# A change to a kernel

A Trainium2 kernel in raw Bass. Each change is traced through the code before it is run; then its result is given, and at the end why.

## The inputs

From the reference program:

~~~python
kernel_name = 'mk_vit_tower_postln_d4_tok_img256_r4_822c09'
~~~

The reference program's inputs, by name, type and shape:

~~~text
x: float32 [16, 3, 96, 96]
L0_tok_W: float32 [64, 768]
L0_tok_b: float32 [64]
L0_attn_ln_w: float32 [64]
L0_attn_ln_b: float32 [64]
L0_attn_Wu: float32 [64, 128]
L0_attn_bu: float32 [128]
L0_attn_Wv: float32 [64, 128]
L0_attn_bv: float32 [128]
L0_attn_Wbase: float32 [64, 128]
L0_attn_bbase: float32 [128]
L0_attn_q_w: float32 [1, 128]
L0_attn_q_b: float32 [1, 128]
L0_attn_k_w: float32 [1, 128]
L0_attn_k_b: float32 [1, 128]
L0_attn_w_rel: float32 [2047]
L0_attn_Wo: float32 [128, 64]
L0_attn_bo: float32 [64]
L0_ffn_gate_w: float32 [64, 8]
L0_ffn_gate_b: float32 [8]
L0_ffn_w1: float32 [8, 64, 256]
L0_ffn_b1: float32 [8, 256]
L0_ffn_w2: float32 [8, 256, 64]
L0_ffn_b2: float32 [8, 64]
L1_attn_nu_log: float32 [64]
L1_attn_theta_log: float32 [64]
L1_attn_gamma_log: float32 [64]
L1_attn_B_re: float32 [64, 64]
L1_attn_B_im: float32 [64, 64]
L1_attn_C_re: float32 [64, 64]
L1_attn_C_im: float32 [64, 64]
L1_ffn_router_w: float32 [8, 64]
L1_ffn_w1: float32 [8, 64, 64]
L1_ffn_b1: float32 [8, 64]
L1_ffn_w2: float32 [8, 64, 64]
L1_ffn_b2: float32 [8, 64]
L2_attn_Wq: float32 [64, 64]
L2_attn_Wk: float32 [64, 64]
L2_attn_Wv: float32 [64, 64]
L2_attn_Wo: float32 [64, 64]
L2_ffn_gamma: float32 [64]
L2_ffn_beta: float32 [64]
L2_ffn_Wr: float32 [64, 8]
L2_ffn_br: float32 [8]
L2_ffn_W1: float32 [8, 64, 128]
L2_ffn_b1: float32 [8, 128]
L2_ffn_W2: float32 [8, 128, 64]
L2_ffn_b2: float32 [8, 64]
L3_attn_W: float32 [64, 64]
L3_ffn_W1: float32 [64, 256]
L3_ffn_b1: float32 [256]
L3_ffn_Wg: float32 [256, 8]
L3_ffn_bg: float32 [8]
L3_ffn_Wd: float32 [8, 256, 64]
L3_ffn_bd: float32 [8, 64]
~~~

## The kernel

This version passes the check below. Parts that the changes do not touch are left out, as marked.

~~~python
from contextlib import ExitStack
import numpy as np
import concourse.bass as bass
from concourse import mybir
ALU = mybir.AluOpType
ACT = mybir.ActivationFunctionType
AX = mybir.AxisListType.X
F32 = mybir.dt.float32
BF16 = mybir.dt.bfloat16
I32 = mybir.dt.int32
P = 128
IMAGES, SIDE, PATCH, CHANNELS = 16, 96, 16, 3
POS = (SIDE // PATCH) ** 2
TOK = IMAGES * POS
D = 64
HALF = TOK // 2
TT, NT = 96, HALF // 96
PER = IMAGES // 2
IN_K = CHANNELS * PATCH * PATCH // P
E = 8
CAP = -(-5 * TOK // (4 * E))
# ... lines 22 to 24 left out
QT = 5
LAST, HALF_KEYS = QT - 1, POS // 2
SCORE_UNITS = [(j, g) for j in (0, 1) for g in range(j + 1)] + [(LAST, s) for s in range(3)] \
    + [(j, g) for j in (2, 3) for g in range(j + 1)]
FT = 5
NEG = -1.0e30
EPS = 1e-5
FMAX = 3.4028234e38
PI = float(np.pi)
WIDTHS = [
    ("tok_w", IN_K * D), ("tok_b_row", P), ("bv_row", P), ("ln_w", 1), ("ln_b", 1),
    ("nu", 1), ("theta", 1), ("gamma_log", 1),
# ... lines 37 to 43 stand in the diff
    ("router_w", 2 * E), ("b1_1", E // 2), ("w1_1", E // 2 * P),
    ("wq2", P), ("wk", P), ("wv2", D),
# ... lines 46 to 53 left out
WCOLS = _at
# ... lines 55 to 68 stand in the diff
    BOFF[_name] = (_at, _at + _w)
# ... lines 70 to 91 stand in the diff
        S = {n: ctx.enter_context(nc.semaphore(n)) for n in SEMS}
        X = sb("patch_sb", [P, IN_K, TOK])
# ... lines 94 to 96 left out
        SL = sb("selectors", [P, SEL1 + SEL2], BF16)
        def w(name, rows=P, r0=0):
            a, b = OFF[name]
            return WT[r0:r0 + rows, a:b]
        def c(name, rows=P, r0=0):
            a, b = COFF[name]
            return CT[r0:r0 + rows, a:b]
        def cb(name, rows=P, r0=0):
            a, b = BOFF[name]
            return BT[r0:r0 + rows, a:b]
        HP = sb("h", [P, HALF])
        XN = sb("xn", [P, HALF])
        XC = sb("centred", [P, HALF])
# ... lines 110 to 112 left out
        RS = sb("rstd", [TT, 4 * NT])
        eps = sb("eps", [P, 2])
        ones = sb("ones", [P, HALF])
        csum = sb("row_sums", [P, 32])
        U, B1, B2 = (sb(n, [P, TOK]) for n in ("u_sb", "base_sb", "base_sw_sb"))
        V = sb("v_sb", [P, 8, P])
        RT = sb("rope_tables", [P, 4, POS])
        QP, QS, KP, KS = (sb(n, [P, TOK]) for n in ("qp", "qs", "kp", "ks"))
        QF, KF = sb("q_rot", [P, TOK]), sb("k_rot", [P, TOK])
        ST, KT = sb("s_biased", [P, 8, POS]), sb("kernel_T", [P, 8, POS])
        UC = sb("u_ctx", [P, TOK])
        lg = sb("logits_sb", [P, 2 * NT, E])
        ex = sb("exp_sb", [P, 2 * NT, E])
        t8 = [sb(f"gate_tmp{i}", [P, 2 * NT, E]) for i in range(4)]
        m6 = [sb(f"gate_col{i}", [P, 2 * NT]) for i in range(6)]
        ohb = sb("onehot_bf", [TT, 2 * NT, E], BF16)
        comb = sb("combine", [P, 2 * NT, E])
        comb3 = sb("combine_parts", [TT, 2 * NT, 4 * E], BF16)
# ... lines 131 to 133 left out
        idle_in = sb("idle_operand", [P, 512], BF16)
# ... lines 135 to 143 stand in the diff
        tt1, tt2 = sb("lru_t1", [P, POS]), sb("lru_t2", [P, POS])
        Cin, Sin, Cout, Sout = (sb(n, [P, POS]) for n in ("rot_in_c", "rot_in_s", "rot_out_c", "rot_out_s"))
        rr = sb("decay", [P, TOK])
# ... lines 147 to 172 left out
        ET = sb("probs3_T", [POS, 8, P])
# ... lines 174 to 180 stand in the diff
        def pieces3(q):
            return ((0, D // 2), (D // 2, D)) if q >= FT - 2 else ((0, D),)
        def y3(q, a, b):
            bank = (4, 0, 1, 2, 3)[q] if a == 0 else {FT - 2: G + 1, FT - 1: MB}[q]
            return PS[0:64 if q == 0 else P, bank, 0:(b - a) * E]
        LT = sb("logits3_T", [P, P + 64])
        R = sb("residual", [P, FT, D])
# ... lines 188 to 190 left out
        PS = ctx.enter_context(nc.psum_tensor("ps", [P, 8, 512], F32))
        ZA, ZB, G, YB, MB = 0, 2, 4, 6, 7
        def two(bank, rows=P, r0=0):
            return PS[r0:r0 + rows, bank:bank + 2, 0:HALF]
        def flat2(bank, n, rows=P):
# ... lines 196 to 198 left out
        psY = PS[:, YB, 0:HALF]
        psVar = PS[0:TT, G, 0:2 * NT]
        psBC = PS[:, G + 1, 0:HALF]
        psBC2 = PS[:, G, 0:HALF]
        psL = PS[0:TT, MB, 0:2 * NT * E].rearrange("p (i e) -> p i e", e=E)
        psN = PS[0:TT, MB, 64:64 + 2 * NT * E].rearrange("p (i e) -> p i e", e=E)
        psCT = PS[0:8 * E, MB, 128:128 + HALF // 2].bitcast(BF16)
        def cols(t):
            return slice(t * TT, (t + 1) * TT)
        psQ = PS[:, ZB:ZB + 2, 0:320].rearrange("p h (j r) -> p h j r", j=QT)
        def slots(x):
            return x[:, :].rearrange("p (j h r) -> p h j r", j=QT, h=2)
        def key_rows(engine, part, h):
            at = 64 + part * IMAGES + h * PER
            engine.dma_start(KB[at:at + PER, :], kp3[:, part, h * NT * D:(h + 1) * NT * D]).then_inc(S["k_bcast"], 16)
# ... lines 214 to 217 left out
        def rows(h):
# ... lines 219 to 229 stand in the diff
            def load(group, sem):
                a, b = OFF[GROUPS[group][0]][0], OFF[GROUPS[group][1]][1]
                sp.dma_start(WT[:, a:b], weights[:, a:b]).then_inc(S[sem], 16)
            load("tok", "tok_w")
            for k in range(IN_K):
                sp.dma_start(X[:, k, :], patches[k]).then_inc(S[f"patch{k}"], 16)
            sp.dma_start(CT[:, :], consts).then_inc(S["const"], 16)
            load("a0", "w_a0")
# ... lines 238 to 243 stand in the diff
            load("r1", "w_r1")
            sp.dma_start(KB[112:120, :], maskk).then_inc(S["maskk"], 16)
            sp.wait_ge(S["zero3"], 3)
            sp.dma_start(BR[0:65:32, :], bias3).then_inc(S["bias3"], 16)
            for g in ("r2", "r3"):
                load(g, "w_" + g)
            for part in range(3):
                sp.wait_ge(S["k_parts"], part + 1)
                key_rows(sp, part, 0)
            for q in range(FT):
                if q < FT - 1:
                    sp.wait_ge(S["out_act"], q + 1)
                else:
                    sp.wait_ge(S["out_dve"], 1)
# ... lines 258 to 261 left out
                else:
                    at = ((q - 1) // 2) * HALF + ((q - 1) % 2) * P
                    sp.dma_start(out[at:at + P, :], O[:, q, :]).then_inc(S["stored"], 16)
            sp.wait_ge(S["stored"], 6 * 16)
        @block.gpsimd
        def _(pool):
            steps = [0]
            def link(ins):
                steps[0] += 1
# ... lines 271 to 277 stand in the diff
                     (REP[:, 1:QT, :, :], NEG), (REP[:, 0, :, 0:8], 3 * NEG), (REP[:, 0, :, 8:SPAD], NEG), (ss[:, :], 1.0)]
# ... lines 279 to 295 left out
            for n, (table, name) in enumerate((("rope_c", "k_w"), ("rope_s", "k_w_sw"), ("rope_c", "k_b"), ("rope_s", "k_b_sw"))):
# ... lines 297 to 303 stand in the diff
            link(pool.tensor_scalar(tt1[:, 0:1], par[:, 6:7], par[:, 6:7], -2.0, ALU.mult, ALU.mult))
            link(pool.tensor_scalar(ck[:, 1:2], tt1[:, 0:1], 1.0, None, ALU.add))
            known = 1
            while known < POS - 1:
# ... lines 308 to 316 left out
                link(pool.tensor_tensor(sk[:, new], sk[:, new], tt2[:, 0:n], ALU.add))
                known += n
            pool.tensor_scalar(Cin[:, :], ck[:, :], par[:, 3:4], None, ALU.mult).then_inc(S["lru_tab"], 1)
# ... lines 320 to 325 stand in the diff
                             cb("id2", 64).unsqueeze(1).to_broadcast([64, POS, D])).then_inc(S["idrep"], 1)
            pool.wait_ge(S["idrep"], 1)
            pool.tensor_copy(QB[64:120, :], cb("selk", 56, 64)).then_inc(S["idrep"], 1)
# ... lines 329 to 331 left out
            for a, b, keys in CUT:
                pool.wait_ge(S["topped"], b * HEADS)
                pool.tensor_tensor(SE[:, a:b, :, 0:keys].rearrange("p j h s -> p (j h) s"),
                                   SC[:, a:b, :, 0:keys].rearrange("p j h s -> p (j h) s"),
                                   top[:, a:b, :, 0].rearrange("p j h -> p (j h)").unsqueeze(2)
                                   .to_broadcast([P, (b - a) * HEADS, keys]), ALU.subtract).then_inc(S["sub2"], 1)
# ... lines 338 to 354 left out
        def _(pe):
            mm = pe.matmul
            def idle(n, bank):
                for _ in range(n):
                    mm(PS[:, bank, :], idle_in[:, 0:P], idle_in[:, :], start=True, stop=True)
# ... lines 360 to 366 left out
            def broadcast(dst, at):
                for t in range(NT):
                    for h in range(2):
                        last = mm(dst[rows(h), cols(t)], RS[:, at + 2 * t + h:at + 2 * t + h + 1].to_broadcast([TT, D]),
# ... lines 371 to 377 stand in the diff
                idle(2, bank)
            def residual(name, stop=False):
                mm(psY, c(name), HP[:, :], start=True, stop=stop, skip_group_check=True)
            def logits(n, src, weight):
                for t in range(NT):
# ... lines 383 to 392 stand in the diff
                        pe.wait_ge(S["act_out"], BASE[n] + ch - 1)
                    for h in range(2):
                        last = mm(PS[:, z + h, 0:HALF], w1[rows(h), ch, :], src[rows(h), :], start=True, stop=True)
                    last.then_inc(S["z_done"], 1)
                def gate(g, bank, after=None):
                    if after is not None:
                        pe.wait_ge(S["gated"], BASE[n] + after + 1)
                    for h in range(2):
                        last = mm(PS[:, bank + h, 0:HALF], sel[:, g, h, :], CT3[:, :], start=True, stop=True)
                    last.then_inc(S["gates"], 1)
                def down(ch):
                    pe.wait_ge(S["gated"], BASE[n] + ch + 1)
                    for h in range(2):
                        last = mm(PS[rows(h), YB, 0:HALF], w2[:, ch, :], HG[:, ch % GRING, h, :],
# ... lines 407 to 463 stand in the diff
                    bias2(False)
                    pe.wait_ge(S["act_out"], BASE[1] + 4)
# ... lines 466 to 469 left out
                else:
# ... lines 471 to 473 left out
                    pe.wait_ge(S["hp"], 6)
                    residual("ident")
                    pe.wait_ge(S["act_out"], BASE[2] + 7)
# ... lines 477 to 479 left out
                    pe.wait_ge(S["act_out"], BASE[2] + 8)
# ... lines 481 to 486 left out
                    down(3)
                    gate(6, ZB, 3)
# ... lines 489 to 494 stand in the diff
            pe.wait_ge(S["tok_w"], 16)
# ... lines 496 to 562 left out
            variance(1)
# ... lines 564 to 577 stand in the diff
            spread(2)
            pe.wait_ge(S["w_r1"], 16)
            pe.wait_ge(S["hp"], 3)
# ... lines 581 to 788 left out
        def _(act):
            steps = [0]
            def link(ins):
                steps[0] += 1
                ins.then_inc(S["act_step"], 1)
                act.wait_ge(S["act_step"], steps[0])
# ... lines 795 to 809 left out
            def hidden(n, func, chunk):
                for ch in chunk:
                    at = BASE[n] + ch
                    act.wait_ge(S["z_done"], at + 1)
                    if at >= RING:
                        act.wait_ge(S["gated"], at - RING + 1)
                    act.activation(HR[:, at % RING, :, :], two(ZA if ch % 2 == 0 else ZB), func,
                                   bias=w(f"b1_{n}")[:, ch:ch + 1]).then_inc(S["act_out"], 1)
# ... lines 818 to 831 left out
            act.activation(halves(B1[:, :]), two(ZA), ACT.Silu, bias=w("bbase")).then_inc(S["silu_base"], 1)
            act.wait_ge(S["proj_base_sw"], 1)
            act.activation(halves(B2[:, :]), two(G), ACT.Silu, bias=w("bbase_sw")).then_inc(S["silu_base"], 1)
# ... lines 835 to 841 left out
            act.wait_ge(S["proj_u"], 1)
# ... lines 843 to 854 stand in the diff
            act.wait_ge(S["w_r1"], 16)
            act.wait_ge(S["exp_in"], 2)
            act.activation(m6[2][0:TT, :], m6[1][0:TT, :], ACT.Tanh, scale=0.5).then_inc(S["exp_out"], 1)
# ... lines 858 to 865 left out
            act.activation(q2b[:, :], qres[0:64, :], ACT.Copy).then_inc(S["q_mid"], 1)
            act.activation(QA[64:128, :], qres[64:128, :], ACT.Copy).then_inc(S["q_low"], 1)
# ... lines 868 to 954 left out
        def _(dve):
            steps = [0]
            def step(ins):
                steps[0] += 1
                ins.then_inc(S["dve_step"], 1)
            def sync():
                dve.wait_ge(S["dve_step"], steps[0])
            def link(ins):
                step(ins)
                sync()
# ... lines 965 to 969 left out
            def variance(k):
                dve.wait_ge(S["sq"], k + 1)
                if k == 4:
                    dve.tensor_copy(in_strips(XC[:, :]), strips(psY)).then_inc(S["xc"], 1)
                else:
                    dve.tensor_copy(XC[:, :], psY).then_inc(S["xc"], 1)
                dve.wait_ge(S["sd"], k + 1 if k < 5 else k + 2)
                n = 4 * NT if k == 5 else 2 * NT
                dve.reciprocal(RS[:, 0:n], SD[0:TT, 0:n]).then_inc(S["rs"], 1)
            def normalise(k, dst, sem, spread=psBC):
                dve.wait_ge(S["bc"], k + 1 if k < 5 else k + 2)
                dve.tensor_tensor(dst, XC[:, :], spread, ALU.mult).then_inc(S[sem], 1)
            def col(x, p, n):
                return x[0:p, 0:n].unsqueeze(2).to_broadcast([p, n, E])
            def t_(x, p, n):
                return x[0:p, 0:n, :]
            def top_first(dst, score, best, tmp, mxi, p, n):
                link(dve.tensor_tensor(t_(tmp, p, n), t_(score, p, n), col(best, p, n), ALU.is_equal))
# ... lines 988 to 1002 stand in the diff
            def top2(n):
                p, k = TT, 2 * NT
                best, kept, first = t8[2], t8[3], t8[1]
# ... lines 1006 to 1008 left out
                dve.tensor_tensor(m6[1][0:p, :], best[0:p, :, 1], best[0:p, :, 0], ALU.subtract).then_inc(S["exp_in"], 1)
# ... lines 1010 to 1034 left out
                dve.tensor_tensor(comb3[:, :, E:4 * E].rearrange("p i (a e) -> p i a e", a=3),
                                  t_(best, p, k).unsqueeze(2).to_broadcast([p, k, 3, E]),
                                  tparts[:, :, :].rearrange("p a i -> p i a").unsqueeze(3).to_broadcast([p, k, 3, E]),
# ... lines 1038 to 1050 stand in the diff
            dve.memset(SL[:, :], 0.0).then_inc(S["rows_zero"], 1)
            dve.memset(CT3[:, :], 0.0).then_inc(S["rows_zero"], 1)
            dve.memset(CTF[:, :], 0.0).then_inc(S["rows_zero"], 1)
            dve.memset(comb3[:, :, 3 * E:4 * E], 0.0).then_inc(S["rows_zero"], 1)
# ... lines 1055 to 1065 left out
            dve.wait_ge(S["hp"], 1)
# ... lines 1067 to 1106 left out
            dve.scalar_tensor_tensor(cen, csum[:, 0:cen_n].unsqueeze(2).to_broadcast([P, cen_n, D]), -1.0 / D, cen,
                                     ALU.mult, ALU.add).then_inc(S["cen_c"], 1)
            def router(n, scaled):
                p, k = TT, 2 * NT
                dve.wait_ge(S["logits"], n + 1)
                if scaled is not None:
                    dve.wait_ge(S["rs"], scaled + 1)
# ... lines 1114 to 1117 left out
                if n == 2:
                    link(dve.tensor_tensor(lg[0:p, :, :], psL, RS[:, 2 * NT:4 * NT].unsqueeze(2).to_broadcast([p, k, E]),
                                           ALU.mult))
                    link(dve.tensor_tensor(lg[0:p, :, :], lg[0:p, :, :],
                                           BRC[:, :].unsqueeze(1).to_broadcast([p, k, E]), ALU.add))
            def in_order(x):
# ... lines 1124 to 1156 stand in the diff
            def by_image(ap):
# ... lines 1158 to 1183 left out
            dve.tensor_tensor(strips(HP[:, :]), in_strips(XC[:, :]), in_strips(psBC), ALU.mult).then_inc(S["hp"], 1)
# ... lines 1185 to 1327 left out
def _constants():
    cst = np.zeros((P, CCOLS), np.float32)
    bcs = np.zeros((P, BCOLS), np.float32)
    def put(dst, off, name, a, r0=0):
        s, e = off[name]
        dst[r0:r0 + a.shape[0], s:e] = a.reshape(a.shape[0], -1)
# ... lines 1334 to 1340 left out
    ang = (freq[:, None] * np.arange(POS)[None, :])
    put(cst, COFF, "rope_c", np.concatenate([np.cos(ang), np.cos(ang)]))
# ... lines 1343 to 1351 stand in the diff
    hit = (np.arange(IMAGES)[:, None] == image) & real
    diag = np.arange(8)[:, None] == own
# ... lines 1354 to 1356 left out
    put(bcs, BOFF, "selk", np.tile(hit, (3, 1)).astype(np.float32), 64)
# ... lines 1358 to 1366 left out
    sels = np.concatenate([sel1.reshape(8 * E, -1), sel2.reshape(8 * E, -1)], 1)
    bf = mybir.dt.np(BF16)
    return cst, bcs.astype(bf), sels.astype(bf), np.ascontiguousarray(mask).astype(bf)
def _pack(i):
    pk = np.zeros((P, WCOLS), np.float32)
    def put(name, a, r0=0):
        s, e = OFF[name]
        pk[r0:r0 + a.shape[0], s:e] = a.reshape(a.shape[0], -1)
    def col(name, a):
        put(name, a.reshape(-1, 1))
    def both(name, a):
        put(name, a)
        put(name, a, 64)
# ... lines 1380 to 1384 left out
    def over(name, a):
        put(name, np.tile(a.reshape(1, -1), (P, 1)))
# ... lines 1387 to 1389 left out
    put("tok_b_row", np.tile(i["L0_tok_b"], 2).reshape(1, -1))
# ... lines 1391 to 1406 left out
    at = np.arange(POS)
    both("bias_rel", i["L0_attn_w_rel"][MPE - 1 + at[:, None] - at[None, :]])
    put("Wo", i["L0_attn_Wo"])
    put("bo_row", np.tile(i["L0_attn_bo"], 2).reshape(1, -1))
    def parts(name, b2):
# ... lines 1412 to 1420 stand in the diff
    put("lru_c2", np.concatenate([ci, cr]))
    put("w2_1", i["L1_ffn_w2"].reshape(E // 2, P, D).transpose(1, 0, 2))
# ... lines 1423 to 1443 left out
    both("w1_3", i["L3_ffn_W1"])
    put("Wg", i["L3_ffn_Wg"].reshape(2, P, E).transpose(1, 0, 2))
# ... lines 1446 to 1451 stand in the diff
    i = {k: np.asarray(v) for k, v in inputs.items()}
    side = SIDE // PATCH
    x = i["x"].reshape(IMAGES, CHANNELS, side, PATCH, side, PATCH).transpose(1, 3, 5, 0, 2, 4)
    cst, bcs, sels, mask = _constants()
    arrays = {
        "patches": np.ascontiguousarray(x.reshape(IN_K, P, TOK)),
        "weights": _pack(i),
        "consts": cst,
# ... lines 1460 to 1465 stand in the diff
    args = [nc.dram_tensor(n, a.shape, mybir.dt.from_np(a.dtype), kind="ExternalInput").ap()
            for n, a in arrays.items()]
    scratch = nc.dram_tensor("k_scratch", (3, TOK, D), BF16, kind="Internal").ap()
# ... lines 1469 to 1472 left out
~~~

## The check

Each version is built for the chip and then run in the instruction-level simulator with its race detector on. The run must end, and the outputs must be finite and agree with the reference within bounds. A version can fail by a data race, a semaphore race, a deadlock, NaN or inf, wrong values, a read of memory that it has not written, or a refusal by the build. The simulator fills memory that was never written with NaN and refuses most reads of bytes that still belong to an earlier tile.

## Change 1, to the kernel above

~~~diff
--- before.py
+++ after.py
@@ -37,7 +37,7 @@
     ("bu", 1), ("bbase", 1), ("bbase_sw", 1),
     ("q_w", 1), ("q_b", 1), ("q_w_sw", 1), ("q_b_sw", 1), ("k_w", 1), ("k_b", 1), ("k_w_sw", 1), ("k_b_sw", 1),
     ("Wu", P), ("Wbase", P), ("Wbase_sw", P), ("Wv", P), ("bias_rel", POS), ("Wo", D), ("bo_row", P),
-    ("gate_w", 2 * E), ("gb0", E), ("b1_0", 2 * E), ("b2_0", P), ("w1_0", 2 * E * P),
+    ("gate_w", 2 * E), ("gb0", E), ("w1_0", E * P),
     ("w2_0", 2 * E * D),
     ("lru_c1", D), ("lru_c2", D), ("w2_1", E // 2 * D), ("b2_1", P), ("wo2", P), ("w2_2", E * D), ("b2_2", P),
     ("lru_b1", P), ("lru_b2", P),
@@ -55,14 +55,14 @@
 GROUPS = {"tok": ("tok_w", "gamma_log"), "a0": ("bu", "bo_row"), "f0": ("gate_w", "w1_0"), "f0b": ("w2_0", "w2_0"),
           "cen": ("lru_c1", "b2_2"), "r1": ("lru_b1", "w1_1"), "r2": ("wq2", "w1_2"), "r3": ("W3", "Wd")}
 CONST_WIDTHS = [("ident", P), ("ident2", P), ("centre", P), ("mean", 2), ("rope_c", POS), ("rope_s", POS), ("sign", 1),
-                ("first", E)]
+                ("first", E), ("slot_id", E)]
 COFF = {}
 _at = 0
 for _name, _w in CONST_WIDTHS:
     COFF[_name] = (_at, _at + _w)
     _at += _w
 CCOLS = _at
-BCONST_WIDTHS = [("ones_tri", 2 * TT), ("ident", P), ("id2", D), ("selk", (QT + 1) * P)]
+BCONST_WIDTHS = [("ones_tri", 2 * TT), ("ident", P), ("id2", D), ("selk", (QT + 1) * P), ("slot_base", 2 * NT * E)]
 BOFF = {}
 _at = 0
 for _name, _w in BCONST_WIDTHS:
@@ -70,22 +70,28 @@
     _at += _w
 BCOLS = _at
 SEL1, SEL2 = 2 * E * P, E * P
+SLOT_STEP = 1024
+SAT = 3.3895313892515355e38
+LIMIT_A = 2.0 ** -64
+LIMIT_B = 0.5 * (1 + 2.0 ** -20) * 2.0 ** 64 / SAT
 SEMS = """tok_w const bconst sels maskk patch0 patch1 patch2 patch3 patch4 patch5
 w_a0 w_f0 w_f0b w_cen w_r1 w_r2 w_r3
 zero3 rows_c wo_c cen_c wr_gam wr_bet_mm wr_bet rows_zero still topped replaced filled idrep
+iota0 rows0 x0_t x0_ready slot slot_b slot_in disp_dve disp_pool xd_done xd_in z0 h0_dve h0_act ys_done ys_in
+put_dve put_pool gate0 gate0_b gate0_in back
 acc sq xc var sd rs bc hp xn
 dve_step act_step pool_step
 lru_exp lru_ang lru_sin lru_tab
 proj_base proj_base_sw proj_v proj_u silu_base silu_v silu_u rope_tab rope_in q_ready k_ready qk_done kern_ready ctx_done uc_ready
 logits exp_in exp_out onehot counted comb_split comb_turned comb_t ctf_ready gates z_done act_out gated y_done
-guard_read guarded
+guarded
 lru_u lru_w
 k_done q_done v2_done q_hi q_rest q_mid q_low q_parts k_parts k_bcast v2_ready score_mm score_red late_keys late_keys_in top_in top_out top_sum sub2 exp2_out norm2
 prob2 prob2_t prob2_copied ctx2_done ctx2_ready
 x3_done x3_ready s3_done h3_t h3_copied exp3_in exp3_out p3_ready p3_t p3_copied0 p3_copied1
 h3_ready y3_done comb3_done wd_c logits3_T logits3_in bias3 bias3_c bias3_split hres hres_in tile3 ss
 out_act out_dve stored""".split()
-def tower(nc, patches, weights, consts, bconsts, sels, maskk, bias3, scratch, out):
+def tower(nc, patches, weights, consts, bconsts, sels, maskk, iota, rows0, bias3, scratch, out):
     with ExitStack() as ctx:
         def sb(name, shape, dt=F32):
             return ctx.enter_context(nc.sbuf_tensor(name, shape, dt))
@@ -135,9 +141,23 @@
         RING, GRING = 8, 4
         HR = sb("hidden", [P, RING, 2, HALF])
         HG = sb("hidden_gated", [P, GRING, 2, HALF])
-        RY = sb("guard_y", [P, HALF])
+        DT = HR[0:CAP, :, :, :]
+        IN_X, SLOTS = 4, E * CAP
+        x_flat, g_flat = X[:, :, :].rearrange("p k t -> p (k t)"), HG[:, :, :, :].rearrange("p g h n -> p (g h n)")
+        DS = [x_flat[0:TT, i * SLOTS:(i + 1) * SLOTS] for i in range(IN_X)] \
+            + [g_flat[0:TT, i * SLOTS:(i + 1) * SLOTS] for i in range(2 * NT - IN_X)]
+        IO = sb("slot_iota", [TT, SLOTS])
+        BR0 = sb("bias0_rows", [33, E * D])
+        XK = sb("x0_tok", [TT, 2 * NT, D])
+        slot = sb("slot_of_token", [TT, 2 * NT])
+        SLB = KP[:, :].rearrange("p (h n) -> p h n", h=2)
+        XD = sb("x0_slots", [P, SLOTS // 2])
+        HD = [[x[:, 0:4 * CAP] for x in pair] for pair in ((U, B1), (B2, UC))]
+        YP, YN = (x[0:CAP, 0:E * D].rearrange("p (s f) -> p s f", s=2) for x in (KS, QP))
+        YS = QF[0:CAP, 0:E * D].rearrange("p (e d) -> p e d", d=D)
+        PB = QS[:, 0:HALF]
+        RY, RX = sb("guard_y", [P, HALF]), sb("limits_y", [P, HALF])
         nf = sb("nonfinite", [P, HALF], I32)
-        np_, nm = sb("plus_inf", [P, HALF]), sb("minus_inf", [P, HALF])
         par = sb("lru_par", [P, 8])
         kint = sb("lru_turns", [P, 1], I32)
         ck, sk = sb("lru_cos", [P, POS]), sb("lru_sin_sb", [P, POS])
@@ -174,7 +194,7 @@
         HB = sb("h_by_image", [POS, PER, P])
         HH = HR[:, 0:2, :, :].rearrange("p c h n -> p c (h n)")
         BR = sb("bias3_rows", [65, E * D])
-        BT3, BR3 = sb("bias3_bf", [65, E * D], BF16), sb("bias3_rest", [65, E * D])
+        BT3, BR3 = sb("bias3_bf", [65, E * D], BF16), KF[0:65, 0:E * D]
         BD3 = sb("bias3_parts", [65, E * D], BF16)
         one3 = sb("ones_bf", [65, P], BF16)
         YM = X[:, :, :].rearrange("p k t -> p (k t)")[:, 0:FT * (E + 1) * D].rearrange("p (i d e) -> p i d e", e=E + 1, d=D)
@@ -219,11 +239,24 @@
             return slice(h * 64, h * 64 + 64)
         def img(b):
             return (b % 2) * 64, b // 2
-        FFN = {0: (2 * E, lambda ch: ch // 2), 1: (E // 2, lambda ch: ch), 2: (E, lambda ch: ch)}
-        BASE = {0: 0, 1: 2 * E, 2: 2 * E + E // 2}
-        GBASE = {0: 0, 1: E, 2: E + E // 2}
-        CHUNKS = 2 * E + E // 2 + E
-        GATE_AT = {0: [G] * (2 * E - 4) + [ZA] * 2 + [ZB] * 2, 1: [G, ZA, ZB, G], 2: [G, ZA, G, ZB, ZA, G, ZB, ZA]}
+        FFN = {1: E // 2, 2: E}
+        BASE = {1: 0, 2: E // 2}
+        CHUNKS = E // 2 + E
+        GATE_AT = {1: [G, ZA, ZB, G], 2: [G, ZA, G, ZB, ZA, G, ZB, ZA]}
+        PUT_DVE, PUT_POOL = [0, 1, 4, 3, 6], [5, 2, 7]
+        POOL_TILE = 2 * NT - 1
+        def putter(e):
+            return ("put_dve", PUT_DVE.index(e) + 1) if e in PUT_DVE else ("put_pool", PUT_POOL.index(e) + 1)
+        def staged(x):
+            return x.rearrange("p (g s f) -> p s g f", g=2, s=2)
+        psD = PS[:, G, 0:SLOTS // 2]
+        psS = [PS[0:CAP, bank, 0:4 * D] for bank in (MB, G + 1)]
+        psBack = PS[:, G, 0:HALF]
+        def token_ids():
+            return SLB[0:CAP, :, :].rearrange("p h n -> p (h n)")
+        def put_rows(engine, e):
+            return engine.tensor_scalar(DT[:, e, :, :].rearrange("p h n -> p (h n)"), token_ids(),
+                                        c("slot_id", CAP)[:, e:e + 1], None, ALU.is_equal)
         block = ctx.enter_context(nc.Block())
         @block.sync
         def _(sp):
@@ -238,6 +271,9 @@
             load("cen", "w_cen")
             load("f0", "w_f0")
             sp.dma_start(BT[:, :], bconsts).then_inc(S["bconst"], 16)
+            sp.dma_start(IO[:, :], iota).then_inc(S["iota0"], 16)
+            sp.dma_start(BR0[0:4, :], rows0[0:4, :]).then_inc(S["rows0"], 16)
+            sp.dma_start(BR0[32:33, :], rows0[4:5, :]).then_inc(S["rows0"], 16)
             sp.wait_ge(S["rows_zero"], 4)
             sp.dma_start(SL[0:8 * E, :], sels).then_inc(S["sels"], 16)
             load("f0b", "w_f0b")
@@ -271,7 +307,7 @@
                 ins.then_inc(S["pool_step"], 1)
                 pool.wait_ge(S["pool_step"], steps[0])
             def gates32(n):
-                pool.wait_ge(S["comb_t"], n + 1)
+                pool.wait_ge(S["comb_t"], n)
                 pool.tensor_copy(CTF[0:8 * E, :], CT3[0:8 * E, :]).then_inc(S["ctf_ready"], 1)
             fills = [(eps[:, 0:1], EPS), (eps[:, 1:2], EPS * EPS), (ones[:, :], 1.0), (SC[:, :, :, :], NEG), (PR[:, :, :, :], 0.0), (VB[:, :, :, :], 0.0),
                      (warm[:, :], 0.0), (rr[:, :], 1.0),
@@ -297,7 +333,6 @@
                 pool.tensor_scalar(RT[:, n, :], c(table), w(name), None, ALU.mult).then_inc(S["rope_tab"], 1)
             pool.wait_ge(S["rope_tab"], 4)
             pool.tensor_tensor(RT[:, 2, :], RT[:, 2, :], RT[:, 3, :], ALU.add).then_inc(S["rope_tab"], 1)
-            gates32(0)
             pool.wait_ge(S["lru_sin"], 2)
             link(pool.tensor_scalar(rr[:, :], rr[:, :], par[:, 1:2], None, ALU.mult))
             link(pool.tensor_copy(sk[:, 1:2], par[:, 5:6]))
@@ -320,6 +355,13 @@
             pool.tensor_scalar(Sin[:, :], sk[:, :], par[:, 3:4], c("sign"), ALU.mult, ALU.mult).then_inc(S["lru_tab"], 1)
             pool.tensor_scalar(Cout[:, :], ck[:, :], c("sign"), None, ALU.mult).then_inc(S["lru_tab"], 1)
             pool.tensor_scalar(Sout[:, :], sk[:, :], -1.0, None, ALU.mult).then_inc(S["lru_tab"], 1)
+            pool.wait_ge(S["iota0"], 16)
+            pool.wait_ge(S["slot"], 1)
+            pool.tensor_scalar(DS[POOL_TILE], IO[:, :], slot[:, POOL_TILE:POOL_TILE + 1], None, ALU.is_equal)\
+                .then_inc(S["disp_pool"], 1)
+            pool.wait_ge(S["slot_in"], 1)
+            for e in PUT_POOL:
+                put_rows(pool, e).then_inc(S["put_pool"], 1)
             gates32(1)
             pool.wait_ge(S["bconst"], 16)
             pool.tensor_copy(KB[0:64, :].rearrange("p (s e) -> p s e", s=POS),
@@ -371,7 +413,7 @@
                                   c("ident", TT)[:, 0:TT], start=True, stop=True)
                 last.then_inc(S["bc"], 1)
             def spread(k):
-                bank = MB if k == 4 else ZA
+                bank = {1: YB, 4: MB}.get(k, ZA)
                 idle(0 if k in (1, 3, 4) else 3, bank)
                 pe.wait_ge(S["rs"], k + 1)
                 broadcast(psBC, 0)
@@ -383,10 +425,10 @@
                     last = mm(PS[0:TT, MB, 2 * E * t:2 * E * (t + 1)], src[:, cols(t)], weight, start=True, stop=True)
                 last.then_inc(S["logits"], 1)
             def ffn(n, src):
-                chunks, gate_of = FFN[n]
+                chunks = FFN[n]
                 w1 = w(f"w1_{n}").rearrange("p (c f) -> p c f", f=P)
                 w2 = w(f"w2_{n}").rearrange("p (c d) -> p c d", d=D)
-                sel = (SL[:, 0:SEL1] if n != 1 else SL[:, SEL1:SEL1 + SEL2]).rearrange("p (g h f) -> p g h f", h=2, f=P)
+                sel = (SL[:, 0:SEL1] if n == 2 else SL[:, SEL1:SEL1 + SEL2]).rearrange("p (g h f) -> p g h f", h=2, f=P)
                 def up(ch):
                     z = ZA if ch % 2 == 0 else ZB
                     if ch >= 2:
@@ -407,57 +449,23 @@
                                   start=False, stop=(ch == chunks - 1), skip_group_check=True)
                     last.then_inc(S["y_done"], 1)
                 def bias2(start):
-                    pe.wait_ge(S["ctf_ready"], n + 1)
+                    pe.wait_ge(S["ctf_ready"], n)
                     mm(psY, w(f"b2_{n}"), CTF[:, :], start=start, stop=False, skip_group_check=True)
-                early = {0: (2, 4), 1: (4, 4), 2: (5, 5)}[n]
-                for ch in range(early[0]):
+                early = {1: 4, 2: 5}[n]
+                for ch in range(early):
                     up(ch)
-                if n == 0:
-                    pe.wait_ge(S["onehot"], 1)
-                    pe.wait_ge(S["bconst"], 16)
-                    tri = cb("ones_tri", TT).rearrange("p (a t) -> p a t", a=2)
-                    mm(psN, tri[:, 1, :], ohb[:, :, :], start=True, stop=False, skip_group_check=True)
-                    for k in range(2 * NT - 1):
-                        later = 2 * NT - 1 - k
-                        last = mm(psN[:, k + 1:2 * NT, :], tri[:, 0, :],
-                                  ohb[:, k, :].unsqueeze(1).to_broadcast([TT, later, E]),
-                                  start=False, stop=(later == 1), skip_group_check=True)
-                    last.then_inc(S["counted"], 1)
-                for ch in range(early[0], early[1]):
-                    up(ch)
-                pe.wait_ge(S["comb_split"], n + 1)
+                pe.wait_ge(S["comb_split"], n)
                 for t in range(NT):
                     last = pe.transpose(psCT[:, cols(t)], comb3[:, 2 * t:2 * t + 2, :].rearrange("p i e -> p (i e)"),
                                         cb("ident", TT)[:, 0:TT])
                 last.then_inc(S["comb_turned"], 1)
                 if n == 1:
                     residual("ident2")
-                if n == 0:
-                    up(4)
                 if n == 2:
                     up(5)
-                pe.wait_ge(S["comb_t"], n + 1)
+                pe.wait_ge(S["comb_t"], n)
                 pe.wait_ge(S["sels"], 16)
-                if n == 0:
-                    gate(0, G)
-                    up(5)
-                    bias2(True)
-                    up(6)
-                    up(7)
-                    for pair in range(1, E - 2):
-                        gate(pair, G, 2 * pair - 1)
-                        down(2 * pair - 2)
-                        down(2 * pair - 1)
-                        for ch in (2 * pair + 6, 2 * pair + 7):
-                            if ch < chunks:
-                                up(ch)
-                    pe.wait_ge(S["act_out"], chunks - 1)
-                    gate(E - 2, ZA)
-                    pe.wait_ge(S["act_out"], chunks)
-                    gate(E - 1, ZB)
-                    for ch in range(chunks - 6, chunks):
-                        down(ch)
-                elif n == 1:
+                if n == 1:
                     gate(0, G)
                     pe.wait_ge(S["act_out"], BASE[1] + 3)
                     gate(1, ZA)
@@ -489,6 +497,104 @@
                     gate(7, ZA, 4)
                     for ch in range(4, chunks):
                         down(ch)
+            def experts0():
+                w1 = w("w1_0").rearrange("p (e c f) -> p e c f", c=2, f=P)
+                w2 = w("w2_0").rearrange("p (e c d) -> p e c d", c=2, d=D)
+                slots = SLOTS // 2
+                def before_up(s):
+                    for g in range(2):
+                        mm(PS[:, 2 * s + g, 0:4 * CAP].rearrange("p (j n) -> p j n", j=4),
+                           BR0[0:4, (2 * s + g) * P:(2 * s + g + 1) * P],
+                           c("ident")[0:4, 0:4].unsqueeze(2).to_broadcast([4, 4, CAP]),
+                           start=True, stop=False, skip_group_check=True)
+                def dispatch(i):
+                    if i == POOL_TILE:
+                        pe.wait_ge(S["disp_pool"], 1)
+                    else:
+                        pe.wait_ge(S["disp_dve"], i + 1)
+                    for g in range(2):
+                        last = mm(psD[rows(g), :], XK[:, i, :], DS[i][:, g * slots:(g + 1) * slots],
+                                  start=(i == 0), stop=(i == 2 * NT - 1), skip_group_check=True)
+                    return last
+                def up(s):
+                    pe.wait_ge(S["xd_in"], s + 1)
+                    for r in range(2):
+                        for ch in range(2):
+                            for g in range(2):
+                                j = 2 * r + ch
+                                last = mm(PS[:, 2 * s + g, j * CAP:(j + 1) * CAP], w1[rows(g), 2 * s + r, ch, :],
+                                          XD[rows(g), (2 * s + r) * CAP:(2 * s + r + 1) * CAP],
+                                          start=False, stop=True, skip_group_check=True)
+                    last.then_inc(S["z0"], 1)
+                def before_down(s):
+                    mm(psS[s].rearrange("p (g f) -> p g f", g=2), ones[32:33, 0:CAP], staged(BR0[32:33, :])[:, s],
+                       start=True, stop=False, skip_group_check=True)
+                def down(s):
+                    for g in range(2):
+                        pe.wait_ge(S["h0_act" if g == 0 else "h0_dve"], s + 1)
+                        for r in range(2):
+                            e = 4 * g + 2 * s + r
+                            for ch in range(2):
+                                last = mm(psS[s][:, (2 * g + r) * D:(2 * g + r + 1) * D], HD[s][g][:, (2 * r + ch) * CAP:(2 * r + ch + 1) * CAP], w2[:, e, ch, :],
+                                          start=False, stop=(ch == 1), skip_group_check=True)
+                    last.then_inc(S["ys_done"], 1)
+                def bring_back(s):
+                    pe.wait_ge(S["ys_in"], s + 1)
+                    for g in range(2):
+                        for r in range(2):
+                            e = 4 * g + 2 * s + r
+                            sem, count = putter(e)
+                            pe.wait_ge(S[sem], count)
+                            for h in range(2):
+                                last = mm(psBack[rows(h), :], YS[:, e, :], DT[:, e, h, :],
+                                          start=(s == g == r == 0), stop=(s == g == r == 1), skip_group_check=True)
+                    return last
+                idle(4, YB)
+                pe.wait_ge(S["bconst"], 16)
+                pe.wait_ge(S["onehot"], 1)
+                tri = cb("ones_tri", TT).rearrange("p (a t) -> p a t", a=2)
+                mm(psN, tri[0:1, 0, :], cb("slot_base", 1).rearrange("p (i e) -> p i e", e=E),
+                   start=True, stop=False, skip_group_check=True)
+                mm(psN, tri[:, 1, :], ohb[:, :, :], start=False, stop=False, skip_group_check=True)
+                for k in range(2 * NT - 1):
+                    later = 2 * NT - 1 - k
+                    last = mm(psN[:, k + 1:2 * NT, :], tri[:, 0, :],
+                              ohb[:, k, :].unsqueeze(1).to_broadcast([TT, later, E]),
+                              start=False, stop=(later == 1), skip_group_check=True)
+                last.then_inc(S["counted"], 1)
+                pe.wait_ge(S["rows0"], 32)
+                pe.wait_ge(S["x0_ready"], 2 * NT)
+                before_up(0)
+                pe.wait_ge(S["slot"], 1)
+                for h in range(2):
+                    for t in range(NT):
+                        i = h * NT + t
+                        last = mm(PS[:, ZB + h, cols(t)], slot[:, i:i + 1].to_broadcast([TT, P]), c("ident", TT)[:, 0:TT],
+                                  start=True, stop=True)
+                last.then_inc(S["slot_b"], 1)
+                for i in range(3):
+                    dispatch(i)
+                before_down(0)
+                dispatch(3)
+                dispatch(4)
+                pe.wait_ge(S["slot_in"], 1)
+                before_up(1)
+                dispatch(5).then_inc(S["xd_done"], 1)
+                up(0)
+                up(1)
+                pe.wait_ge(S["gate0"], 1)
+                for t in range(NT):
+                    for h in range(2):
+                        last = mm(psBC[rows(h), cols(t)], m6[3][0:TT, 2 * t + h:2 * t + h + 1].to_broadcast([TT, D]),
+                                  c("ident", TT)[:, 0:TT], start=True, stop=True)
+                last.then_inc(S["gate0_b"], 1)
+                pe.wait_ge(S["w_f0b"], 16)
+                down(0)
+                pe.wait_ge(S["gate0_in"], 1)
+                before_down(1)
+                down(1)
+                bring_back(0)
+                bring_back(1).then_inc(S["back"], 1)
             pe.wait_ge(S["still"], 1)
             idle(6, ZA)
             pe.wait_ge(S["filled"], 3)
@@ -564,14 +670,13 @@
             pe.wait_ge(S["xc"], 2)
             pe.wait_ge(S["w_f0"], 16)
             logits(0, XC, w("gate_w"))
+            for t in range(NT):
+                last = pe.transpose(PS[0:TT, ZA, t * P:(t + 1) * P], XC[:, cols(t)], c("ident"))
+            last.then_inc(S["x0_t"], 1)
             spread(1)
-            pe.wait_ge(S["w_f0b"], 16)
-            pe.wait_ge(S["hp"], 2)
-            ffn(0, HP)
+            experts0()
+            residual("ident")
             idle(2, ZA)
-            pe.wait_ge(S["guard_read"], 1)
-            residual("ident")
-            idle(4, ZA)
             pe.wait_ge(S["guarded"], 1)
             mm(psY, c("centre"), RY[:, :], start=False, stop=True, skip_group_check=True).then_inc(S["acc"], 1)
             variance(2)
@@ -843,12 +948,28 @@
             act.activation(halves(U[:, :]), two(YB), ACT.Silu, bias=w("bu")).then_inc(S["silu_u"], 1)
             table(ACT.Sqrt)
             square(1, "acc", 2)
+            act.wait_ge(S["x0_t"], 1)
+            act.wait_ge(S["rs"], 2)
+            for t in range(NT):
+                for h in range(2):
+                    act.activation(XK[:, h * NT + t, :], PS[0:TT, ZA, t * P + h * D:t * P + (h + 1) * D], ACT.Copy,
+                                   scale=RS[:, 2 * t + h:2 * t + h + 1]).then_inc(S["x0_ready"], 1)
             table(ACT.Exp)
             act.wait_ge(S["exp_in"], 1)
             act.activation(ex[0:TT, :, :], t8[0][0:TT, :, :], ACT.Exp).then_inc(S["exp_out"], 1)
-            act.wait_ge(S["w_f0"], 16)
-            hidden(0, ACT.Relu, range(2 * E))
+            act.wait_ge(S["slot_b"], 1)
+            act.activation(SLB[:, :, :], two(ZB), ACT.Copy).then_inc(S["slot_in"], 1)
             table(ACT.Sqrt)
+            act.wait_ge(S["xd_done"], 1)
+            for s in range(2):
+                act.activation(XD[:, 2 * s * CAP:2 * (s + 1) * CAP], psD[:, 2 * s * CAP:2 * (s + 1) * CAP], ACT.Copy)\
+                   .then_inc(S["xd_in"], 1)
+            for s in range(2):
+                act.wait_ge(S["z0"], s + 1)
+                act.activation(HD[s][0], PS[:, 2 * s, 0:4 * CAP], ACT.Relu)\
+                   .then_inc(S["h0_act"], 1)
+            act.wait_ge(S["gate0_b"], 1)
+            act.activation(PB[:, :], psBC, ACT.Copy).then_inc(S["gate0_in"], 1)
             square(2, "acc", 3)
             square(3, "acc", 4)
             table(ACT.Gelu)
@@ -988,15 +1109,10 @@
                 link(dve.tensor_tensor(t_(tmp, p, n), t_(tmp, p, n),
                                        c("first", p).unsqueeze(1).to_broadcast([p, n, E]), ALU.mult))
                 link(dve.tensor_reduce(mxi[0:p, 0:n], t_(tmp, p, n), AX, ALU.max))
-                link(dve.tensor_tensor(t_(dst, p, n), t_(tmp, p, n), col(mxi, p, n), ALU.is_equal))
-            def split_gates(n):
-                link(dve.tensor_copy(comb3[:, :, 0:E], comb[0:TT, :, :]))
-                link(dve.tensor_tensor(t8[1][0:TT, :, :], comb[0:TT, :, :], comb3[:, :, 0:E], ALU.subtract))
-                link(dve.tensor_copy(comb3[:, :, E:2 * E], t8[1][0:TT, :, :]))
-                dve.tensor_tensor(comb3[:, :, 2 * E:3 * E], t8[1][0:TT, :, :], comb3[:, :, E:2 * E],
-                                  ALU.subtract).then_inc(S["comb_split"], 1)
+                if dst is not None:
+                    link(dve.tensor_tensor(t_(dst, p, n), t_(tmp, p, n), col(mxi, p, n), ALU.is_equal))
             def turned_gates(n):
-                dve.wait_ge(S["comb_turned"], n + 1)
+                dve.wait_ge(S["comb_turned"], n)
                 dve.tensor_copy(CT3[0:8 * E, :], psCT).then_inc(S["comb_t"], 1)
                 if n == 2:
                     normalise(5, HP[:, :], "hp", psY)
@@ -1038,13 +1154,12 @@
                                   ALU.mult).then_inc(S["comb_split"], 1)
                 turned_gates(n)
             def gate_hidden(n):
-                chunks, gate_of = FFN[n]
-                for ch in range(chunks):
+                for ch in range(FFN[n]):
                     at = BASE[n] + ch
                     dve.wait_ge(S["act_out"], at + 1)
                     if at >= GRING:
                         dve.wait_ge(S["y_done"], at - GRING + 1)
-                    dve.wait_ge(S["gates"], GBASE[n] + gate_of(ch) + 1)
+                    dve.wait_ge(S["gates"], at + 1)
                     dve.tensor_tensor(HG[:, at % GRING, :, :], HR[:, at % RING, :, :], two(GATE_AT[n][ch]), ALU.mult)\
                        .then_inc(S["gated"], 1)
             dve.memset(idle_in[:, :], 0.0).then_inc(S["still"], 1)
@@ -1124,33 +1239,60 @@
                 return x.rearrange("p (h t) e -> p h t e", h=2)
             def by_tile(x):
                 return x.rearrange("p (t h) e -> p h t e", h=2)
+            def experts0():
+                k = 2 * NT
+                count = t8[1][0:TT, :, :]
+                dve.wait_ge(S["counted"], 1)
+                link(dve.tensor_tensor(count, psN, ohb[:, :, :], ALU.mult))
+                dve.tensor_reduce(slot[:, :], count, AX, ALU.add).then_inc(S["slot"], 1)
+                dve.wait_ge(S["slot"], 1)
+                dve.wait_ge(S["iota0"], 16)
+                for i in range(POOL_TILE):
+                    dve.tensor_scalar(DS[i], IO[:, :], slot[:, i:i + 1], None, ALU.is_equal).then_inc(S["disp_dve"], 1)
+                dve.wait_ge(S["exp_out"], 1)
+                link(dve.tensor_reduce(m6[2][0:TT, :], ex[0:TT, :, :], AX, ALU.add))
+                dve.reciprocal(m6[3][0:TT, :], m6[2][0:TT, :]).then_inc(S["gate0"], 1)
+                dve.wait_ge(S["slot_in"], 1)
+                def put(n):
+                    put_rows(dve, PUT_DVE[n]).then_inc(S["put_dve"], 1)
+                def relu(s):
+                    dve.wait_ge(S["z0"], s + 1)
+                    dve.tensor_scalar(HD[s][1], PS[:, 2 * s + 1, 0:4 * CAP], 0.0, None,
+                                      ALU.max).then_inc(S["h0_dve"], 1)
+                def finite(s):
+                    dve.wait_ge(S["ys_done"], s + 1)
+                    step(dve.tensor_scalar(YP[:, s, :], psS[s], 0.0, SAT, ALU.max, ALU.min))
+                    step(dve.tensor_scalar(YN[:, s, :], psS[s], 0.0, -SAT, ALU.min, ALU.max))
+                    sync()
+                    dve.tensor_tensor(staged(YS[:, :, :].rearrange("p e d -> p (e d)"))[:, s], YP[:, s, :].rearrange("p (g f) -> p g f", g=2),
+                                      YN[:, s, :].rearrange("p (g f) -> p g f", g=2),
+                                      ALU.add).then_inc(S["ys_in"], 1)
+                put(0)
+                put(1)
+                put(2)
+                relu(0)
+                put(3)
+                relu(1)
+                put(4)
+                finite(0)
+                finite(1)
+                dve.wait_ge(S["gate0_in"], 1)
+                dve.wait_ge(S["back"], 1)
+                step(dve.tensor_tensor(RY[:, :], psBack, PB[:, :], ALU.mult))
+                step(dve.tensor_scalar(nf[:, :], psBack, LIMIT_A, LIMIT_B, ALU.mult, ALU.mult))
+                sync()
+                link(dve.tensor_scalar(RX[:, :], nf[:, :], 1.0e4, None, ALU.mult))
+                dve.copy_predicated(RY[:, :], nf[:, :], RX[:, :]).then_inc(S["guarded"], 1)
             variance(1)
             router(0, 1)
             link(dve.tensor_reduce(m6[0][0:TT, :], lg[0:TT, :, :], AX, ALU.max))
+            top_first(None, lg, m6[0], t8[1], m6[1], TT, 2 * NT)
+            dve.tensor_tensor(in_order(ohb[:, :, :]), by_tile(t8[1][0:TT, :, :]), by_tile(col(m6[1], TT, 2 * NT)), ALU.is_equal)\
+               .then_inc(S["onehot"], 1)
             dve.tensor_tensor(t8[0][0:TT, :, :], lg[0:TT, :, :], col(m6[0], TT, 2 * NT), ALU.subtract)\
                .then_inc(S["exp_in"], 1)
             normalise(1, HP[:, :], "hp")
-            top_first(t8[2], lg, m6[0], t8[1], m6[1], TT, 2 * NT)
-            dve.tensor_copy(in_order(ohb[:, :, :]), by_tile(t8[2][0:TT, :, :])).then_inc(S["onehot"], 1)
-            dve.wait_ge(S["exp_out"], 1)
-            link(dve.tensor_reduce(m6[2][0:TT, :], ex[0:TT, :, :], AX, ALU.add))
-            link(dve.reciprocal(m6[3][0:TT, :], m6[2][0:TT, :]))
-            link(dve.tensor_tensor(comb[0:TT, :, :], t8[2][0:TT, :, :], col(m6[3], TT, 2 * NT), ALU.mult))
-            dve.wait_ge(S["counted"], 1)
-            link(dve.tensor_scalar(by_tile(t8[1][0:TT, :, :]), in_order(psN), CAP + 0.5, None, ALU.is_lt))
-            link(dve.tensor_tensor(comb[0:TT, :, :], comb[0:TT, :, :], t8[1][0:TT, :, :], ALU.mult))
-            split_gates(0)
-            turned_gates(0)
-            gate_hidden(0)
-            dve.wait_ge(S["y_done"], 2 * E)
-            dve.tensor_copy(RY[:, :], psY).then_inc(S["guard_read"], 1)
-            dve.wait_ge(S["guard_read"], 1)
-            step(dve.tensor_scalar(np_[:, :], RY[:, :], FMAX, 1.0e4, ALU.is_gt, ALU.mult))
-            step(dve.tensor_scalar(nm[:, :], RY[:, :], -FMAX, 1.0e4, ALU.is_lt, ALU.mult))
-            step(dve.tensor_scalar(nf[:, :], RY[:, :], 0.0, 0.0, ALU.mult, ALU.not_equal))
-            sync()
-            link(dve.tensor_tensor(np_[:, :], np_[:, :], nm[:, :], ALU.subtract))
-            dve.copy_predicated(RY[:, :], nf[:, :], np_[:, :]).then_inc(S["guarded"], 1)
+            experts0()
             variance(2)
             normalise(2, HP[:, :], "hp")
             dve.wait_ge(S["lru_tab"], 4)
@@ -1343,9 +1485,11 @@
     put(cst, COFF, "rope_s", np.concatenate([-np.sin(ang), np.sin(ang)]))
     put(cst, COFF, "sign", np.concatenate([np.ones((64, 1)), -np.ones((64, 1))]))
     put(cst, COFF, "first", np.tile(E - np.arange(E), (P, 1)))
+    put(cst, COFF, "slot_id", SLOT_STEP * np.arange(E)[None, :] + np.arange(P)[:, None] + 1)
     put(bcs, BOFF, "ones_tri", np.stack([np.ones((TT, TT)), np.triu(np.ones((TT, TT)))], 1))
     put(bcs, BOFF, "ident", eye)
     put(bcs, BOFF, "id2", np.concatenate([eye64, eye64]))
+    put(bcs, BOFF, "slot_base", np.tile(SLOT_STEP * np.arange(E), 2 * NT).reshape(1, -1))
     slot = np.arange(QT * P)
     image, own = (slot % P) // 64 * PER + slot % 8, slot % 64 // 8
     real = slot // P * 8 + own < POS
@@ -1412,9 +1556,9 @@
         diag(name, np.tile(b2, (4, 1)))
     diag("gate_w", i["L0_ffn_gate_w"])
     over("gb0", i["L0_ffn_gate_b"])
-    put("b1_0", i["L0_ffn_b1"].reshape(2 * E, P).T)
-    parts("b2_0", i["L0_ffn_b2"])
-    both("w1_0", i["L0_ffn_w1"].transpose(1, 0, 2).reshape(D, 2 * E * P))
+    w10 = i["L0_ffn_w1"].transpose(1, 0, 2).reshape(D, 2, E * P)
+    put("w1_0", w10[:, 0])
+    put("w1_0", w10[:, 1], 64)
     put("w2_0", i["L0_ffn_w2"].reshape(2 * E, P, D).transpose(1, 0, 2))
     cr, ci = i["L1_attn_C_re"].T, i["L1_attn_C_im"].T
     put("lru_c1", np.concatenate([cr, ci]))
@@ -1446,6 +1590,9 @@
     over("bg", i["L3_ffn_bg"])
     put("Wd", i["L3_ffn_Wd"].reshape(E, 2, P, D).transpose(2, 1, 3, 0))
     return pk
+def _rows0(b1, b2):
+    by_bank = b1.reshape(2, 2, 2, 2, P).transpose(2, 3, 1, 0, 4)
+    return np.concatenate([by_bank.reshape(4, 4 * P), b2.reshape(1, E * D)], 0).astype(np.float32)
 def kernel(**inputs):
     import concourse.bacc as bacc
     from concourse.bass_utils import run_bass_kernel_spmd as run
@@ -1460,6 +1607,9 @@
         "bconsts": bcs,
         "sels": sels,
         "maskk": mask,
+        "iota": np.tile((SLOT_STEP * np.arange(E)[:, None] + np.arange(CAP)[None, :] + 1).reshape(1, -1), (TT, 1))
+        .astype(np.float32),
+        "rows0": _rows0(i["L0_ffn_b1"], i["L0_ffn_b2"]),
         "bias3": np.tile(i["L3_ffn_bd"].T.reshape(1, -1), (3, 1)).astype(np.float32),
     }
     nc = bacc.Bacc("TRN2", target_bir_lowering=False, num_devices=1)
~~~

### Trace

Step 1, hunks in order.
- Weights: `b1_0` and `b2_0` go, `w1_0` halves to E*P.
- Constants: `slot_id`, `slot_base`, SAT and LIMIT_A/B are added.
- Semaphores: 22 new names, `guard_read` gone.
- SBUF: new IO, BR0, XK, slot, XD, RX. Aliases: DT on HR, DS on X and HG, SLB on KP, HD on U/B1/B2/UC, YP/YN/YS/PB on KS/QP/QF/QS. BR3 moves onto KF.
- Tables: FFN and BASE are renumbered and GBASE goes; psD and psBack sit in bank 4, psS in banks 7 and 5.
- SP: loads for iota and rows0.
- Pool: `gates32(0)` removed, tile 5 and three puts added.
- PE: ffn 0 replaced by `experts0`.
- ACT: XK, SLB, XD, relu and PB copies.
- DVE: new routing, dispatch and guard.
- Host packing of the new arrays.

Step 2, sizes. TOK=576, HALF=288, CAP=90, SLOTS=720. X holds 6*576=3456 words and DS[0..3] need 2880. HG holds 2304 and DS[4..5] need 1440. DT is HR[0:90], 8 slots of 2x288. HD takes 360 of 576 columns, YS 512 of 576. Every view fits. New tiles add 2880+2048+1536+24+1440+1152, with 128 bytes of constants, about 9208. Removed are 4672 of weights, 2304 of `np_`/`nm` and 2048 of BR3, about 9024. Growth is near 200 bytes. The named semaphores come to under 200, below the 256 on the core, of which some are reserved.

Step 3, arguments and loads. The dict order patches, weights, consts, bconsts, sels, maskk, iota, rows0, bias3 matches the `tower` signature. Two rows0 loads share one semaphore, and the only wait is 32, the whole total, so no partial count is trusted. IO is read behind `iota0` 16 on both DVE and Pool.

Step 4, slot numbers. `slot_base` adds 1024*e, up to 7168 = 7*1024, exact in bf16. The triangular product gives an inclusive rank in the tile, and the loop adds earlier tiles. psN times `ohb`, reduced over e, gives 1024e+rank. Iota holds 1024e+n+1 for n<90, so ranks above 90 match nothing; a rank is at most 576, so it cannot reach the next expert. `slot_id` has the same p+1. Is `ohb` in order h*NT+t? `in_order` on the output and `by_tile` on both inputs say so, and XK uses `h*NT + t` with scale column `2 * t + h`. The orders agree.

Step 5, the first matmul layer. `_rows0` transposes (g,s,r,ch) to row 2r+ch and column (2s+g)*P. `before_up` selects row j with ident[0:4,0:4] and weights (2s+g)*P. `up` writes block j=2r+ch with w1[rows(g), 2s+r, ch], and the host split puts experts 0-3 in rows 0-63 and 4-7 in rows 64-127. XD columns (2s+r)*CAP match psD's half g of the iota. Row tiles 0 and 64 might collide in one bank: g chooses bank 2s+g, so they never share one.

Step 6, the second layer. psS column (2g+r)*64 receives expert 4g+2s+r; `staged` splits (g s f) with f=128, the same index. The bias opens the bank with start=True over all 256 columns and the later writes accumulate. `finite` writes back through the same view, so YS[:, e] is expert e. `bring_back` contracts 90 slots with DT[:, e, h]; start falls once per h, on different quadrants of bank 4.

Step 7, bank reuse.
- Bank 0: transposes for XK follow `xc` 2. ACT's `two(ZA)` Silu precedes its `square(1)`, which DVE awaited before XC. `before_up(0)` awaits all six `x0_ready`.
- Banks 2 and 3: the slot broadcast is copied by ACT; `before_up(1)` follows `slot_in`.
- Bank 7: psN is last read by `count`; `before_down(0)` comes after PE's `slot` wait.
- Bank 5: `normalise(1)` reads psBC, then DVE raises `gate0` later in its FIFO; PE writes psBC only then. psS[1] follows `gate0_in`.
- Bank 4: psD is read by ACT before `xd_in` 2, which `up(1)` awaits, and psBack comes later. `variance(2)` returns to it after `guarded`.
- Bank 6: idle(4, YB) comes after `xc` 2, behind `sq`.
All ordered.

Step 8, a removed wait. `pe.wait_ge(S["hp"], 2)` is gone, yet `residual("ident")` still reads HP. DVE issues `normalise(1)` before `experts0`. PE then waits on `slot`, raised by a later DVE instruction after a linked one. The Trainium skill's PSUM page calls the VectorE queue strict FIFO. Is completion order thereby given? The same kernel relies on it wherever counted semaphores such as `gated` name one particular DVE instruction, and several waits, `put_dve` 5 and `ys_in` 2, lie between. The order stands, through `slot` rather than `hp`.

Step 9, renumbered counters. comb_split, comb_turned, comb_t and ctf_ready lose ffn 0's increment and their waits drop from n+1 to n. `logits` still counts ffn 0 and keeps n+1. BASE goes 16→0 and 20→4; modulo 8 and modulo 4 these give the same slots. gates: four and eight, one per chunk, so `at + 1` holds. HR is next written by ACT after ffn 1's `up`, which PE issues after `bring_back`, so DT is no longer in use.

Step 10, progress. PE's dispatch(5) needs Pool past the LRU tables, which need `lru_sin` 2. From XK to square(3) the ACT code shows no sine, and DVE needs `lru_tab` 4 before layer 1's statistics; so the sine precedes this block. DVE: five DS tiles, gate0 after exp, then `slot_in`. ACT: x0, exp, slot_b, xd, z0, gate0_b. PE: x0_t, counted, slot_b, xd_done, z0, gate0_b, ys_done, back. No cycle. DVE waits gate0_in only after `finite(1)`, whose ys_done 2 comes from PE after gate0_in, which ACT supplies alone.

Step 11, the guard. nf = psBack*0.5(1+2^-20)/SAT, stored as int32. A finite ordinary value gives 0 and RY stays. At ±SAT it is slightly above 0.5, so rounding to nearest gives ±1; a truncating conversion would miss it, but this matters only if an expert overflows. The Trainium skill does not say how the store rounds. RY and nf are synced before RX and the predicated copy.

Step 12, operands. DVE takes one PSUM tensor in each new instruction; Pool touches only SBUF. ACT Copy takes a [96,1] pointer scale, and the ScalarE page allows pointer scale; Copy's own restrictions are not printed. K=1 operands both start at partition 32. BR3 on KF depends on left-out split lines, which are not printed.

Step 13, weighing. No printed line gives a fault. Residual doubts are BR3's hidden user, the pointer scale on Copy, and rounding in the guard. The riskiest new access is PE's HP read without `hp`, closed by `pe.wait_ge(S["slot"], 1)`. The forecast is a pass.

Verdict before the run: it passes the check (chance of passing: 77 in 100).

### Result

The version passed the check. It also gave the right result on a Trainium2 chip.

## Why change 1 passed

A near version failed with a data race:

~~~text
PsumBankConflict: PSUM bank conflict (core 0): DVE READ(ps) and the earlier PE WRITE(ps) both use PSUM bank 7, partitions 0-31, and nothing orders them: the earlier instruction is PE instruction #147 and engine DVE is only synchronized with PE instructions through #135.
Prior Instruction I-440 :  PE Matmult wait:S[bconst]>=16 out=[dt.float32@ps_set+3648:[[4096, 96], [1, 48]]] in=[dt.bfloat16@bconsts_sb_set+1152:[[1200, 1], [1, 48]], dt.bfloat16@bconsts_sb_set:[[1200, 1], [1, 96]]] start_tensor_calc=True stop_tensor_calc=False tile_size=(32, 128) tile_position=(0, 0) 
[cut]
~~~

From that version to this one (the hunks that bear on the fault; 12 others are left out):

~~~diff
--- before.py
+++ after.py
@@ -547,10 +550,10 @@
                                           start=(s == g == r == 0), stop=(s == g == r == 1), skip_group_check=True)
                     return last
+                idle(4, YB)
                 pe.wait_ge(S["bconst"], 16)
+                pe.wait_ge(S["onehot"], 1)
                 tri = cb("ones_tri", TT).rearrange("p (a t) -> p a t", a=2)
                 mm(psN, tri[0:1, 0, :], cb("slot_base", 1).rearrange("p (i e) -> p i e", e=E),
                    start=True, stop=False, skip_group_check=True)
-                idle(4, YB)
-                pe.wait_ge(S["onehot"], 1)
                 mm(psN, tri[:, 1, :], ohb[:, :, :], start=False, stop=False, skip_group_check=True)
                 for k in range(2 * NT - 1):
~~~

The easiest place to break is bank 7, where `psL` (columns 0 to 47) and `psN` (from column 64) lie side by side. After `logits(0, XC, w("gate_w"))`, DVE's `router(0, 1)` has to read `psL`; the lines for n == 0 are left out. PE's next write to that bank is the `slot_base` matmul into `psN`.

In this version `pe.wait_ge(S["onehot"], 1)` stands before that matmul. `onehot` is raised by DVE after `router(0, 1)` and after linked steps that use `lg`, so the logits read is over.

The near version waited only for `bconst` there. It issued `idle(4, YB)` and the `onehot` wait after the matmul. Its message names PE #147, I-440, waiting `S[bconst]>=16` and writing `ps_set+3648`. That is 7*512+64, the start of `psN`. DVE was synchronized with PE only through #135. The message does not name the DVE read's operand; it is likely the `psL` read.

The rule is in the message and on the PSUM page: two engines may not touch one bank and 32-partition quadrant at once without order, even at disjoint columns. The moved `idle` writes bank 6 and plays no part in the named pair.

The trace in hindsight. The forecast was right, but step 7 missed the deciding place. For bank 7 it checked `count` and `before_down(0)`, not the `psL` read against the first `psN` matmul, so "All ordered" was true without that check.

Step 12 is false twice. "K=1 operands both start at partition 32" fits `before_down`; the `slot_base` matmul is also K=1 and starts at partition 0. "one PSUM tensor in each new instruction" should be at most one: the five `DS` compares read none.

Steps 10 and 12 rested partly on left-out lines: the sine, and the users of `BR3`. The pass settles these, and the build's acceptance of the pointer scale on Copy. The result does not say whether any expert overflowed, so how the int32 store rounds there is not shown.

To carry over. When a matmul is added or moved ahead of a wait, find the last read or write by each other engine of any tensor in the same PSUM bank and quadrant, disjoint columns included, and name the wait that orders it before the matmul's write.
